# A change to a kernel

A Trainium2 kernel in Tile. Each change is traced through the code before it is run; then its result is given, and at the end why.

## The inputs

From the reference program:

~~~python
kernel_name = 'mk_cond_resid_d2_seqx_r2_6e4bb0'
_drawn_inputs = setup_inputs
def setup_inputs(seed: int=0):
    np.random.seed(seed)
    _w = jnp.asarray
    def _rec_inputs():
        import jax
        import jax.numpy as jnp
        _rk = jax.random.key(seed)
        x = -1.528e-05 + 0.9999 * jax.random.normal(jax.random.fold_in(_rk, 1), (128, 128, 512), jnp.float32)
        _lenS = 128 - jax.random.randint(jax.random.fold_in(_rk, 7), (128,), 0, max(1, 128 // 4) + 1, jnp.int32)
        _lenS2 = 128 - jax.random.randint(jax.random.fold_in(_rk, 8), (128,), 0, max(1, 128 // 4) + 1, jnp.int32)
        cond_1024 = -0.00608245 + 1.00131 * jax.random.normal(jax.random.fold_in(_rk, 11), (128, 512), jnp.float32)
        return (x, cond_1024)
    x, cond_1024 = _rec_inputs()
    def _L0_cond_setup():
        import jax, jax.numpy as jnp
        import numpy as np
        LATENT = 512
        key = jax.random.key(seed)
        k1, k2, k3, k4 = jax.random.split(key, 4)
        B, T, D = (64, 256, LATENT)
        h_t = jax.random.normal(k1, (B, D), dtype=jnp.float32)
        z = jax.random.normal(k2, (B, T, D), dtype=jnp.float32)
        bound = 1.0 / np.sqrt(2 * D)
        W = jax.random.uniform(k3, (D, 2 * D), minval=-bound, maxval=bound, dtype=jnp.float32)
        b = jax.random.uniform(k4, (D,), minval=-bound, maxval=bound, dtype=jnp.float32)
        alpha = jnp.full((D,), 0.1, dtype=jnp.float32)
        return {'h_t': h_t, 'z': z, 'W': W, 'b': b, 'alpha': alpha}
    _L0_cond_all = _L0_cond_setup()
    _L0_cond_in = {k: v for k, v in _L0_cond_all.items() if k in ('W', 'b', 'alpha')}
    del _L0_cond_all
    def _L1_cond_setup():
        import jax, jax.numpy as jnp
        import numpy as np
        N, T, D, H = (64, 256, 512, 512)
        key = jax.random.key(seed)
        k1, k2, k3, k4 = jax.random.split(key, 4)
        x = jax.random.normal(k1, (N, T, D), dtype=jnp.float32)
        h0 = jax.random.normal(k2, (N, H), dtype=jnp.float32)
        Wx = jax.random.normal(k3, (D, H), dtype=jnp.float32) / jnp.sqrt(jnp.float32(D))
        Wh = jax.random.normal(k4, (H, H), dtype=jnp.float32) / jnp.sqrt(jnp.float32(H))
        b = jnp.zeros((H,), dtype=jnp.float32)
        return {'x': x, 'h0': h0, 'Wx': Wx, 'Wh': Wh, 'b': b}
    _L1_cond_all = _L1_cond_setup()
    _L1_cond_in = {k: v for k, v in _L1_cond_all.items() if k in ('Wx', 'Wh', 'b')}
    del _L1_cond_all
    return {'x': x, 'cond_1024': cond_1024, 'L0_cond_W': _L0_cond_in['W'], 'L0_cond_b': _L0_cond_in['b'], 'L0_cond_alpha': _L0_cond_in['alpha'], 'L1_cond_Wx': _L1_cond_in['Wx'], 'L1_cond_Wh': _L1_cond_in['Wh'], 'L1_cond_b': _L1_cond_in['b']}
def setup_inputs(seed=0):
    import zlib
    import numpy as np
    out = dict(_drawn_inputs(seed))
    spreads = {'L0_cond_alpha': (0.10000000149011612, 0.6), 'L1_cond_b': (0.0, 0.1)}
    factors = {'L0_cond_b': 26.719}
    for name, (base, spread) in spreads.items():
        noise = np.random.default_rng([zlib.crc32(name.encode()), seed]).standard_normal(out[name].shape)
        drawn = base * np.exp(spread * noise) if base else spread * noise
        out[name] = jnp.asarray(drawn.astype(out[name].dtype))
    for name, factor in factors.items():
        out[name] = (out[name] * factor).astype(out[name].dtype)
    return out
~~~

## The kernel

This version passes the check below.

~~~python
from contextlib import ExitStack
import concourse.bass as bass
import concourse.tile as tile
from concourse import mybir
from concourse._compat import with_exitstack
F32 = mybir.dt.float32
AF = mybir.ActivationFunctionType
ALU = mybir.AluOpType
@with_exitstack
def kernel_body(
    ctx: ExitStack,
    tc: tile.TileContext,
    x: bass.AP,
    cond: bass.AP,
    w0: bass.AP,
    b0: bass.AP,
    alpha: bass.AP,
    wx1: bass.AP,
    wh1: bass.AP,
    b1: bass.AP,
    out: bass.AP,
):
    nc = tc.nc
    N, T, D = x.shape
    P = 128
    C = D // P
    Q = 4
    S = 32
    G = 4
    H = G // 2
    NG = T // G
    LAG = 2 * G
    assert N == P and D == Q * C * S and T % G == 0
    const = ctx.enter_context(tc.tile_pool(name="const", bufs=1))
    xpool = ctx.enter_context(tc.tile_pool(name="xpool", bufs=6))
    opool = ctx.enter_context(tc.tile_pool(name="opool", bufs=3))
    tpool = ctx.enter_context(tc.tile_pool(name="tpool", bufs=5))
    spool = ctx.enter_context(tc.tile_pool(name="spool", bufs=1))
    cpool = ctx.enter_context(tc.tile_pool(name="cpool", bufs=2))
    hpool = ctx.enter_context(tc.tile_pool(name="hpool", bufs=2))
    work = ctx.enter_context(tc.tile_pool(name="work", bufs=2))
    psum = ctx.enter_context(tc.tile_pool(name="psum", bufs=1, space=bass.MemoryType.PSUM))
    plan = []
    def at(time, fn, *args):
        plan.append((time, len(plan), fn, args))
    STATE, PRODUCT = 3.57, 1.73
    start, clock = [], 17.0
    for t in range(T + LAG + 4):
        start.append(clock)
        g, k = divmod(t, G)
        of_step = 1 if k == G - 1 else 2
        layers = (t < T) + (t >= LAG)
        groups = (g + 1 < NG) + (1 <= g <= NG)
        busy = STATE * layers + PRODUCT * of_step * groups + (STATE if t < G - 1 else 0.0)
        clock += max(busy, STATE + (3.0 if t < T else 0.7))
    x_in = {}
    x_view = x.rearrange("(a i) t (q r) -> t q i a r", i=S, q=Q)
    o_view = out.rearrange("(a i) t (q r) -> t q i a r", i=S, q=Q)
    both = (nc.sync, nc.scalar)
    def load_x(t, engine=nc.sync):
        x_in[t] = xpool.tile([P, C, P], F32, tag="x", name=f"x_{t}")
        for q in range(Q):
            engine.dma_start(out=x_in[t][q * S : (q + 1) * S], in_=x_view[t, q])
    def store(t, o):
        for q in range(Q):
            engine = both[q % 2] if t == T - 1 else nc.sync
            engine.dma_start(out=o_view[t, q], in_=o[q * S : (q + 1) * S])
    w_in = {}
    def load_w0(h, name):
        view = w0.rearrange("(a i) (h q r) -> h q i a r", i=S, h=2, q=Q)[h]
        tile_ = tpool.tile([P, C, G, P], F32, tag="T", name=f"{name}_in")
        w_in[name] = tile_.rearrange("p a m r -> p (a m) r")
        for q in range(Q):
            both[q % 2].dma_start(out=w_in[name][q * S : (q + 1) * S], in_=view[q])
    def load_w1(w, name):
        view = w.rearrange("(q c j) n -> q j c n", q=Q, c=C)
        tile_ = tpool.tile([P, C, G, P], F32, tag="T", name=f"{name}_in")
        w_in[name] = tile_.rearrange("p c m r -> p c (m r)")
        for q in range(Q):
            nc.sync.dma_start(out=w_in[name][q * S : (q + 1) * S], in_=view[q])
    rows = const.tile([P, S], F32, tag="rows", name="rows")
    per_feature = const.tile([P, S], F32, tag="per_feature", name="per_feature")
    leak = const.tile([P, C], F32, tag="leak", name="leak")
    cond_in = work.tile([P, C, P], F32, tag="s", name="cond_in")
    condT = const.tile([P, C, P], F32, tag="condT", name="condT")
    def load_small():
        nc.gpsimd.memset(rows, 0.0)
        cond_view = cond.rearrange("(a i) (q r) -> q i a r", i=S, q=Q)
        for q in range(Q):
            nc.gpsimd.dma_start(out=cond_in[q * S : (q + 1) * S], in_=cond_view[q])
        for i, v in enumerate((b0, alpha, b1)):
            view = v.rearrange("(q c j) -> q c j", q=Q, c=C)
            for q in range(Q):
                nc.gpsimd.dma_start(
                    out=rows[q * S + i * C : q * S + i * C + C], in_=view[q]
                )
    def small_vectors():
        nc.vector.transpose(per_feature, rows)
        nc.vector.tensor_scalar(leak, per_feature[:, C : 2 * C], -1.0, 1.0, ALU.mult, ALU.add)
    def from_natural(dst, src):
        nc.vector.transpose(
            dst.rearrange("p c (a i) -> p c a i", i=S), src.rearrange("p a (c j) -> p c a j", j=S)
        )
    def to_natural(dst, src):
        nc.vector.transpose(
            dst.rearrange("p a (c j) -> p c a j", j=S), src.rearrange("p c (a i) -> p c a i", i=S)
        )
    def transpose_w0(w_T, name, kc):
        nc.vector.transpose(
            w_T[:, kc].rearrange("p m (q i) -> p m q i", i=S),
            w_in[name].rearrange("p (q m) (c j) -> p c m q j", q=Q, j=S)[:, kc],
        )
    def permute_w1(w_P, name, kc):
        nc.scalar.copy(
            w_P[:, kc].rearrange("p m (q j) -> p m q j", q=Q),
            w_in[name][:, kc].rearrange("p (q m j) -> p m q j", q=Q, m=C),
        )
    class Layer:
        def __init__(self, name, bias):
            self.name, self.bias = name, bias
            self.sums, self.kept, self.bank, self.pre, self.state = {}, {}, {}, {}, {}
            self.w = const.tile([P, C, C, P], F32, tag=f"w{name}", name=f"w{name}")
            self.wh = const.tile([P, C, C, P], F32, tag=f"wh{name}", name=f"wh{name}")
            self.right = {1: self.block(0, 0), 2: self.block(1, 0), 3: self.block(1, 1)}
            for i in (4, 5, 6, 7):
                self.right[i] = const.tile([P, 2, 2, P], F32, tag=f"w{name}{i}", name=f"w{name}{i}")
        def block(self, k, n):
            return self.w[:, 2 * k : 2 * k + 2, 2 * n : 2 * n + 2, :]
        def combine_weights(self, i, eng):
            r, b = self.right, self.block
            one, two = {
                5: (b(0, 1), b(0, 0)), 6: (b(1, 1), r[5]), 7: (b(1, 1), b(0, 1)), 4: (b(1, 0), r[6])
            }[i]
            eng.tensor_tensor(r[i], one, two, ALU.subtract)
        def act(self, g, i, k):
            return ring[g][:, 2 * k : 2 * k + 2, H * i : H * i + H, :]
        def add_up(self, g, i):
            n, a, s = self.name, lambda i, k: self.act(g, i, k), self.sums
            s[g, i] = spool.tile([P, 2, H, P], F32, tag=f"s{n}_{i}", name=f"s{n}_{g}_{i}")
            if i == 1:
                nc.gpsimd.tensor_tensor(s[g, i], a(1, 0), a(1, 1), ALU.add)
            else:
                one, two = {
                    2: (s[g, 1], a(0, 0)), 3: (a(0, 0), a(1, 0)), 4: (a(0, 1), s.get((g, 2)))
                }[i]
                nc.gpsimd.tensor_tensor(s[g, i], one, two, ALU.subtract)
        def left(self, g, i):
            if i in (1, 2, 4):
                return self.act(g, *{1: (0, 0), 2: (0, 1), 4: (1, 1)}[i])
            return self.sums[g, {5: 1, 6: 2, 7: 3, 3: 4}[i]]
        def multiply(self, g, i, tag, first):
            if first:
                self.bank[tag] = psum.tile(
                    [P, 2, H * P], F32, tag=f"ps{tag}{self.name}", name=f"ps{tag}{self.name}_{g}_{i}"
                )
            ps, a, w = self.bank[tag], self.left(g, i), self.right[i]
            for m in range(2):
                for c in range(2):
                    nc.tensor.matmul(
                        ps[:, m], w[:, c, m, :], a[:, c],
                        start=first and m == 0 and c == 0, stop=c == 1, skip_group_check=True,
                    )
        def evacuate(self, dst, tag, half):
            for m in range(2):
                f = 2 * half + m
                nc.scalar.activation(
                    dst[:, m].rearrange("p h b -> p (h b)"), self.bank[tag][:, m], AF.Identity,
                    bias=self.bias[:, f : f + 1],
                )
        def keep(self, g, i, tag, half):
            s = spool.tile([P, 2, H, P], F32, tag=f"k{self.name}_{i}", name=f"k{self.name}_{g}_{i}")
            self.evacuate(s, tag, half)
            self.kept[i] = s
        def result(self, g, i, half):
            self.pre[g, i, half] = cpool.tile(
                [P, 2, H, P], F32, tag=f"c{self.name}_{i}{half}", name=f"c{self.name}_{g}_{i}{half}",
                bufs=1 + i,
            )
            return self.pre[g, i, half]
        def add(self, g, i, half, tag, kept):
            flat = lambda s: s.rearrange("p m h b -> p m (h b)")
            nc.vector.tensor_tensor(
                flat(self.result(g, i, half)), self.bank[tag], flat(self.kept[kept]), ALU.add
            )
        def last(self, g):
            self.evacuate(self.result(g, 1, 0), "x", 0)
        def products(self, g, k, time):
            if not 0 <= g < NG:
                return time
            for i, tag, first, fn, args in (
                ((1, "x", True, self.keep, (g, "p1", "x", 0)),
                 (5, "v", True, self.keep, (g, "p5", "v", 1))),
                ((6, "x", False, self.keep, (g, "u2", "x", 1)),
                 (3, "v", False, self.add, (g, 0, 1, "v", "u2"))),
                ((7, "x", False, self.add, (g, 1, 1, "x", "p5")),
                 (2, "v", True, self.add, (g, 0, 0, "v", "p1"))),
                ((4, "x", False, self.last, (g,)),),
            )[k]:
                at(time, self.multiply, g, i, tag, first)
                time += PRODUCT
                at(time + 0.05, fn, *args)
            return time
        def from_inputs(self, t, half):
            g, k = divmod(t, G)
            return self.pre[g, k // H, half][:, :, k % H]
        def state_bank(self, t, half):
            self.state[t, half] = psum.tile(
                [P, 2, P], F32, tag=f"ps{half}{self.name}", name=f"ps{half}{self.name}_{t}"
            )
            return self.state[t, half]
        def seed(self, t, half):
            nc.scalar.copy(self.state_bank(t, half), self.from_inputs(t, half))
        def state_product(self, t, half, h):
            alone = (t, half) not in self.state
            ps = self.state_bank(t, half) if alone else self.state[t, half]
            for m in range(2):
                for c in range(C):
                    nc.tensor.matmul(
                        ps[:, m], self.wh[:, c, 2 * half + m, :], h[t - 1][:, c],
                        start=alone and m == 0 and c == 0, stop=c == C - 1, skip_group_check=True,
                    )
        def input_product(self, t):
            g, k = divmod(t, G)
            ps = [self.state_bank(t, half) for half in range(2)]
            for c in range(C):
                for m in range(C):
                    nc.tensor.matmul(
                        ps[m // 2][:, m % 2], self.w[:, c, m, :], ring[g][:, c, k],
                        start=c == 0 and m % 2 == 0, stop=False, skip_group_check=True,
                    )
    L0, L1 = Layer("a", per_feature[:, 0:C]), Layer("b", per_feature[:, 2 * C : 3 * C])
    ring = {}
    h0, h1, s0 = {-1: condT}, {-1: condT}, {}
    two = (slice(0, 2), slice(2, 4))
    def prepare_x(t):
        g, k = divmod(t, G)
        if k == 0:
            ring[g] = tpool.tile([P, C, G, P], F32, tag="T", name=f"T_{g}")
        from_natural(ring[g][:, :, k, :], x_in.pop(t))
    def at_of(t):
        g, k = divmod(t, G)
        return ring[g][:, :, k]
    def gate0(t, i):
        if i == 0:
            s0[t] = work.tile([P, C, P], F32, tag="s", name=f"s_{t}")
            h0[t] = hpool.tile([P, C, P], F32, tag="h0", name=f"h0_{t}")
        ps = L0.state.pop((t, i))
        if t < G:
            for m in range(2):
                f = 2 * i + m
                nc.scalar.activation(s0[t][:, f], ps[:, m], AF.Sigmoid, bias=L0.bias[:, f : f + 1])
        else:
            nc.scalar.activation(s0[t][:, two[i]], ps, AF.Sigmoid)
    def mix0(t, i):
        s = s0[t]
        nc.vector.tensor_tensor(s[:, two[i]], s[:, two[i]], at_of(t)[:, two[i]], ALU.mult)
        for m in (2 * i, 2 * i + 1):
            nc.vector.scalar_tensor_tensor(
                s[:, m], h0[t - 1][:, m], leak[:, m : m + 1], s[:, m], ALU.mult, ALU.add
            )
    def tanh0(t, i):
        nc.scalar.activation(h0[t][:, two[i]], s0[t][:, two[i]], AF.Tanh)
    def residual(t, i, h):
        r = at_of(t)[:, two[i]]
        nc.gpsimd.tensor_tensor(r, r, h[t][:, two[i]], ALU.add)
    def tanh1(t, i):
        if i == 0:
            h1[t] = hpool.tile([P, C, P], F32, tag="h1", name=f"h1_{t}")
        ps = L1.state.pop((t, i))
        if t == 0:
            first = work.tile([P, 2, P], F32, tag="first", name=f"first_{i}")
            nc.vector.tensor_tensor(first, ps, L1.from_inputs(t, i), ALU.add)
            ps = first
        nc.scalar.activation(h1[t][:, two[i]], ps, AF.Tanh)
    def finish(t):
        o = opool.tile([P, C, P], F32, tag="o", name=f"o_{t}")
        to_natural(o, at_of(t))
        store(t, o)
    at(0.0, load_small)
    at(0.1, load_x, 0)
    at(0.2, load_w0, 1, "wz")
    at(0.3, load_w0, 0, "wh0")
    at(0.4, load_x, 1, nc.scalar)
    for n, t in enumerate((4, 5, 6, 7)):
        at(0.5 + 0.01 * n, load_x, t)
    at(8.0, prepare_x, 0)
    at(8.01, load_x, 2)
    at(8.02, load_w1, wx1, "wx")
    at(8.03, load_w1, wh1, "wh1")
    for kc in range(C):
        at(8.5 + 0.7 * kc, transpose_w0, L0.w, "wz", kc)
    at(11.5, L0.input_product, 0)
    at(13.0, from_natural, condT, cond_in)
    at(13.1, small_vectors)
    for kc in range(C):
        at(13.5 + 0.7 * kc, transpose_w0, L0.wh, "wh0", kc)
    at(17.0, prepare_x, 1)
    at(17.01, load_x, 3)
    for n, t in enumerate((4, 5)):
        at(17.1 + 0.7 * n, prepare_x, t)
    for n, i in enumerate((5, 7, 6, 4)):
        at(start[0] + (5.0, 9.0, 9.7, 10.4)[n], L0.combine_weights, i, nc.vector)
    for n, t in enumerate((6, 7)):
        at(start[0] + 6.5 + 0.7 * n, prepare_x, t)
    for n, i in enumerate((1, 2, 4, 3)):
        at(start[0] + 8.0 + 1.3 * n, L0.add_up, 1, i)
    at(start[1] + 1.0, prepare_x, 2)
    at(start[2] + 1.0, prepare_x, 3)
    for kc in range(C):
        at(start[2] + 6.0 + 1.5 * kc, permute_w1, L1.w, "wx", kc)
        at(start[5] + 5.0 + 1.5 * kc, permute_w1, L1.wh, "wh1", kc)
    for n, i in enumerate((5, 6, 7, 4)):
        at(start[3] + 3.0 + 1.3 * n, L1.combine_weights, i, nc.gpsimd)
    for t in range(T + LAG):
        g, k = divmod(t, G)
        now = start[t]
        if t + 3 * G < T + G and t + 2 * G < T:
            at(now + 0.01, load_x, t + 2 * G)
        if t < T:
            for i in range(2):
                end = now + STATE * (1 + i) / 2
                at(now + STATE * i / 2, L0.state_product, t, i, h0)
                at(end + 0.05, gate0, t, i)
                at(end + 0.5, mix0, t, i)
                at(end + 1.75, tanh0, t, i)
                if t + 1 >= G and t + 1 < T:
                    at(end + 2.2, L0.seed, t + 1, i)
                at(end + 2.3, residual, t, i, h0)
            now += STATE
        if t < G - 1:
            at(now + 0.6, L0.input_product, t + 1)
            now += STATE
        u = t - LAG
        if u >= 0:
            for i in range(2):
                end = now + STATE * (1 + i) / 2
                at(now + STATE * i / 2, L1.state_product, u, i, h1)
                at(end + 0.05, tanh1, u, i)
                if u + 1 < T:
                    at(end + 0.5, L1.seed, u + 1, i)
                at(end + 0.6, residual, u, i, h1)
            at(end + 1.4, finish, u)
            now += STATE
        now = L0.products(g + 1, k, now)
        now = L1.products(g - 1, k, now)
        if t + LAG < T:
            at(0.45 * start[t] + 0.55 * start[t + 1], prepare_x, t + LAG)
        if k == G - 1:
            a, b, c = start[t + 1], start[t + 2], start[t + 3]
            for i, due0, due1 in (
                (1, a - 0.25 * (a - start[t]), max(a - 0.12 * (a - start[t]), start[t] + STATE + 2.4)),
                (2, a + 0.07 * (b - a), a + 0.2 * (b - a)),
                (4, a + 0.55 * (b - a), a + 0.65 * (b - a)),
                (3, b + 0.45 * (c - b), b + 0.55 * (c - b)),
            ):
                if g + 2 < NG:
                    at(due0, L0.add_up, g + 2, i)
                if g < NG:
                    at(due1, L1.add_up, g, i)
    with tc.manual_schedule():
        for _, _, fn, args in sorted(plan, key=lambda p: p[:2]):
            fn(*args)
_INS = [
    "x", "cond_1024", "L0_cond_W", "L0_cond_b", "L0_cond_alpha",
    "L1_cond_Wx", "L1_cond_Wh", "L1_cond_b",
]
_OUTS = [((128, 128, 512), "float32")]
def kernel(**inputs):
    import numpy as _np
    import concourse.bacc as _bacc
    import concourse.tile as _tile
    from concourse import mybir as _mybir
    from concourse.bass_utils import run_bass_kernel_spmd as _run
    nc = _bacc.Bacc("TRN2", target_bir_lowering=False, num_devices=1)
    arrays, args = {}, []
    for name in _INS:
        a = _np.ascontiguousarray(inputs[name])
        arrays[f"in_{name}_dram"] = a
        args.append(nc.dram_tensor(f"in_{name}_dram", a.shape, _mybir.dt.from_np(a.dtype), kind="ExternalInput").ap())
    for i, (shape, dtype) in enumerate(_OUTS):
        dt = _mybir.dt.from_np(_np.dtype(dtype))
        args.append(nc.dram_tensor(f"out_{i}_dram", shape, dt, kind="ExternalOutput").ap())
    with _tile.TileContext(nc) as tc:
        kernel_body(tc, *args)
    r = _run(nc, [arrays], core_ids=[0])
    got = tuple(r.results[0][f"out_{i}_dram"] for i in range(len(_OUTS)))
    return got[0]
~~~

## The check

Each version is built for the chip and then run in the instruction-level simulator with its race detector on. The run must end, and the outputs must be finite and agree with the reference within bounds. A version can fail by a data race, a semaphore race, a deadlock, NaN or inf, wrong values, a read of memory that it has not written, or a refusal by the build. The simulator fills memory that was never written with NaN and refuses most reads of bytes that still belong to an earlier tile. Tile gives a tile its slot at its first write; tiles of one tag take their slots in the order in which the code first writes them, while other ready work may be reordered; a deadlock over slots is found when the kernel is built.

## Change 1, to the kernel above

~~~diff
--- before.py
+++ after.py
@@ -44,14 +44,16 @@
     def at(time, fn, *args):
         plan.append((time, len(plan), fn, args))
     STATE, PRODUCT = 3.57, 1.73
-    start, clock = [], 17.0
+    def share(t):
+        g, k = divmod(t, G)
+        return (((), (0, 1), (2, 3), (4, 5, 6)) if g == 0 else ((0, 1), (2, 3), (4, 5), (6,)))[k]
+    start, clock = [], 15.0
     for t in range(T + LAG + 4):
         start.append(clock)
-        g, k = divmod(t, G)
-        of_step = 1 if k == G - 1 else 2
+        g = t // G
         layers = (t < T) + (t >= LAG)
         groups = (g + 1 < NG) + (1 <= g <= NG)
-        busy = STATE * layers + PRODUCT * of_step * groups + (STATE if t < G - 1 else 0.0)
+        busy = STATE * layers + PRODUCT * len(share(t)) * groups + (STATE if t < G - 1 else 0.0)
         clock += max(busy, STATE + (3.0 if t < T else 0.7))
     x_in = {}
     x_view = x.rearrange("(a i) t (q r) -> t q i a r", i=S, q=Q)
@@ -184,18 +186,20 @@
             )
         def last(self, g):
             self.evacuate(self.result(g, 1, 0), "x", 0)
-        def products(self, g, k, time):
+        def products(self, g, places, time):
             if not 0 <= g < NG:
                 return time
-            for i, tag, first, fn, args in (
-                ((1, "x", True, self.keep, (g, "p1", "x", 0)),
-                 (5, "v", True, self.keep, (g, "p5", "v", 1))),
-                ((6, "x", False, self.keep, (g, "u2", "x", 1)),
-                 (3, "v", False, self.add, (g, 0, 1, "v", "u2"))),
-                ((7, "x", False, self.add, (g, 1, 1, "x", "p5")),
-                 (2, "v", True, self.add, (g, 0, 0, "v", "p1"))),
-                ((4, "x", False, self.last, (g,)),),
-            )[k]:
+            order = (
+                (1, "x", True, self.keep, (g, "p1", "x", 0)),
+                (5, "v", True, self.keep, (g, "p5", "v", 1)),
+                (6, "x", False, self.keep, (g, "u2", "x", 1)),
+                (3, "v", False, self.add, (g, 0, 1, "v", "u2")),
+                (7, "x", False, self.add, (g, 1, 1, "x", "p5")),
+                (2, "v", True, self.add, (g, 0, 0, "v", "p1")),
+                (4, "x", False, self.last, (g,)),
+            )
+            for place in places:
+                i, tag, first, fn, args = order[place]
                 at(time, self.multiply, g, i, tag, first)
                 time += PRODUCT
                 at(time + 0.05, fn, *args)
@@ -277,35 +281,35 @@
         to_natural(o, at_of(t))
         store(t, o)
     at(0.0, load_small)
-    at(0.1, load_x, 0)
-    at(0.2, load_w0, 1, "wz")
+    at(0.1, load_w0, 1, "wz")
+    at(0.2, load_x, 0)
     at(0.3, load_w0, 0, "wh0")
     at(0.4, load_x, 1, nc.scalar)
     for n, t in enumerate((4, 5, 6, 7)):
         at(0.5 + 0.01 * n, load_x, t)
-    at(8.0, prepare_x, 0)
-    at(8.01, load_x, 2)
-    at(8.02, load_w1, wx1, "wx")
-    at(8.03, load_w1, wh1, "wh1")
+    at(7.0, prepare_x, 0)
+    at(7.01, load_x, 2)
     for kc in range(C):
-        at(8.5 + 0.7 * kc, transpose_w0, L0.w, "wz", kc)
-    at(11.5, L0.input_product, 0)
-    at(13.0, from_natural, condT, cond_in)
-    at(13.1, small_vectors)
+        at(7.5 + 0.7 * kc, transpose_w0, L0.w, "wz", kc)
+    at(10.0, L0.input_product, 0)
+    at(10.1, from_natural, condT, cond_in)
     for kc in range(C):
-        at(13.5 + 0.7 * kc, transpose_w0, L0.wh, "wh0", kc)
-    at(17.0, prepare_x, 1)
-    at(17.01, load_x, 3)
+        at(10.5 + 0.7 * kc, transpose_w0, L0.wh, "wh0", kc)
+    at(14.0, small_vectors)
+    at(14.1, prepare_x, 1)
+    at(14.11, load_x, 3)
+    at(14.12, load_w1, wx1, "wx")
+    at(14.13, load_w1, wh1, "wh1")
     for n, t in enumerate((4, 5)):
-        at(17.1 + 0.7 * n, prepare_x, t)
-    for n, i in enumerate((5, 7, 6, 4)):
-        at(start[0] + (5.0, 9.0, 9.7, 10.4)[n], L0.combine_weights, i, nc.vector)
+        at(14.2 + 0.1 * n, prepare_x, t)
     for n, t in enumerate((6, 7)):
-        at(start[0] + 6.5 + 0.7 * n, prepare_x, t)
+        at(start[0] + 6.0 + 0.1 * n, prepare_x, t)
+    for n, i in enumerate((5, 6, 4, 7)):
+        at(start[0] + 6.5 + 0.1 * n, L0.combine_weights, i, nc.vector)
     for n, i in enumerate((1, 2, 4, 3)):
-        at(start[0] + 8.0 + 1.3 * n, L0.add_up, 1, i)
-    at(start[1] + 1.0, prepare_x, 2)
-    at(start[2] + 1.0, prepare_x, 3)
+        at(start[0] + 6.7 + 0.1 * n, L0.add_up, 1, i)
+    at(start[0] + 7.0, prepare_x, 2)
+    at(start[1] + 7.0, prepare_x, 3)
     for kc in range(C):
         at(start[2] + 6.0 + 1.5 * kc, permute_w1, L1.w, "wx", kc)
         at(start[5] + 5.0 + 1.5 * kc, permute_w1, L1.wh, "wh1", kc)
@@ -324,7 +328,8 @@
                 at(end + 0.5, mix0, t, i)
                 at(end + 1.75, tanh0, t, i)
                 if t + 1 >= G and t + 1 < T:
-                    at(end + 2.2, L0.seed, t + 1, i)
+                    due = start[G] - 1.5 + 0.4 * i if t == G - 1 else end + 2.2
+                    at(due, L0.seed, t + 1, i)
                 at(end + 2.3, residual, t, i, h0)
             now += STATE
         if t < G - 1:
@@ -341,9 +346,11 @@
                 at(end + 0.6, residual, u, i, h1)
             at(end + 1.4, finish, u)
             now += STATE
-        now = L0.products(g + 1, k, now)
-        now = L1.products(g - 1, k, now)
-        if t + LAG < T:
+        now = L0.products(g + 1, share(t), now)
+        now = L1.products(g - 1, share(t), now)
+        if t < G:
+            at((start[2] + 1.0, start[2] + 6.5, start[3] + 0.5, start[3] + 5.8)[t], prepare_x, t + LAG)
+        elif t + LAG < T:
             at(0.45 * start[t] + 0.55 * start[t + 1], prepare_x, t + LAG)
         if k == G - 1:
             a, b, c = start[t + 1], start[t + 2], start[t + 3]
~~~

### Trace

1. The diff, hunk by hunk.
- Hunk 1: `share(t)` gives the product places of a step; `clock` starts at 15.0; `busy` uses `len(share(t))`. Only the list `start` changes, and so plan order.
- Hunk 2: `products` takes `places` into a flat `order`. It touches PSUM tags `psx`/`psv`, the `k…` tiles and the `c…` tiles.
- Hunk 3: the prologue is reordered: loads of `x`, `w0`, `w1`; `prepare_x` 0 to 7; `input_product(0)`; `condT`; `small_vectors`; the L0 `combine_weights` and `add_up(1, i)`. It touches tag `T` (5 slots), tag `x` (6 slots), `r[4..7]` and `s…`.
- Hunk 4: `L0.seed(4, i)` moves to `start[G] - 1.5 + 0.4 * i`, on banks `ps0a`/`ps1a`.
- Hunk 5: the two `products` calls take `share(t)`, and `prepare_x(8..11)` gets fixed times.

2. Clock. For t=0, `share` is empty, so busy = 3.57 + 3.57 = 7.14 and start[1] = 22.14. For t=1 and t=2, busy = 3.57 + 2·1.73 + 3.57 = 10.60, giving start[2] = 32.74 and start[3] = 43.34. For t=3, busy = 3.57 + 3·1.73 = 8.76, so start[4] = 52.10. From t=4, `share` has 2, 2, 2, 1 places, as the old `of_step` counted. The largest index read is start[138], at t=135, and the list holds 140. The removed local `k` in this loop has no reader left.

3. Are all seven products of group 1 still made, in the same order? Places 0,1 run at t=1, 2,3 at t=2 and 4,5,6 at t=3. `order` flattens the old table entry for entry. Later groups take (0,1), (2,3), (4,5), (6,), which is the old split exactly. The L1 call at g=0 has group -1 and returns at `if not 0 <= g < NG`. Nothing is skipped.

4. Does the denser step t=3 replace a bank before its reader? `now` is 46.91. Place 4 multiplies into `x` at 46.91, with its `add` at 48.69. Place 5 opens a new `v` at 48.64; the last reader of the old `v` is place 3's `add` at t=2. Its own `add` is at 50.42. Place 6 goes to `x` with `first` False at 50.37, after place 4's read at 48.69, and `last` reads at 52.15. The next new `psxa` tile is at t=4, at 52.10 + 3.57 = 55.67. `self.bank[tag]` names the intended tile at each read.

5. Does the moved seed find its input? `seed(4, 0)` runs at 50.6 and reads `pre[1, 0, 0]`, created by place 5's `add` at 50.42. `seed(4, 1)` at 51.0 reads `pre[1, 0, 1]`, created by place 3 at t=2. Had the old due time `end + 2.2` = 47.33 been kept, half 0 would have looked up a missing key; the new `due` avoids that. The new bank tiles follow `gate0(3, 1)` at 43.34 + 3.57 + 0.05 = 46.96, the last reader of the old ones. `state_product(4, 0)` comes at 52.10, so `alone` is False.

6. Do the matmuls after that ScalarE seed add to it? The Trainium skill's PSUM page says ScalarE writes leave the `has_written` bits alone, and a matmul without the first flag adds where the bit is set. `input_product(3)` starts each bank once (`c == 0 and m % 2 == 0`) and then writes both halves `m % 2`, setting bits on all 256 columns used. No other start hits those banks before `state_product(4)`. The seed is added to.

7. The first inputs. `wz` is loaded at 0.1 and `x_0` at 0.2. `prepare_x(0)` at 7.0 writes `ring[0]`; `transpose_w0` runs at 7.5, 8.2, 8.9 and 9.6; `input_product(0)` is at 10.0. All four kc slices of `L0.w` and column k=0 precede it. `condT` is written at 10.1, `L0.wh` at 10.5 to 12.6, and `per_feature` and `leak` at 14.0. Their first readers are `state_product(0)` at 15.0, and `gate0(0, 0)` and `mix0(0, 0)` later.

8. Input products 1 to 3 are at start[t] + 4.17: 19.17, 26.31 and 36.91. Their inputs are prepared at 14.1, 22.0 and start[1] + 7 = 29.14. Each bank re-use follows `gate0(t, 1)` at start[t] + 3.62. Residuals touch only column k of their own step, already read. Closed.

9. Slots of tag `T`, in first-write order: `wz` 0.1, `wh0` 0.3, T_0 7.0, `wx` 14.12, `wh1` 14.13, T_1 14.2, T_2 33.74. Five are live at 14.13 at most. T_1 needs one release, and `wz` is last read at 9.6. T_2 needs another, and `wh0` is last read at 12.6. T_3 comes after 52.10, with `wx` last read at 32.74 + 10.5 = 43.24. T_4 comes within t=8, after the `wh1` permutes ending at start[5] + 9.5. Is start[5] + 9.5 before that? Step t=5 alone lasts 10.49, so yes. T_5 at t=12 follows `finish(3)` at t=11. Every release is earlier in the plan than the write needing it, so no slot cycle arises.

10. Slots of tag `x`: x_0, x_1, x_4 to x_7 fill six. x_2 at 7.01 follows `prepare_x(0)` at 7.0; x_3 at 14.11 follows `prepare_x(1)` at 14.1. x_8 at 15.01 has the slots of x_4 and x_5, freed at 14.2 and 14.3. At 22.15, x_9 finds 6, 7 and 2 also gone. x_10 is loaded at 32.75 and x_11 at 43.35.

11. Are x_8 to x_11 loaded before their new `prepare_x`? These run at 33.74, 39.24, 43.84 and 49.14, against loads at 15.01, 22.15, 32.75 and 43.35. The dictionary `x_in` holds each key. The first reader of columns 2 and 3 of T_2 is `add_up(2, 1)` at 52.10 - 2.19 = 49.91, after 49.14. This is the narrowest gap in the plan, and it holds.

12. Weight combinations on VectorE. The order is now 5, 6, 4, 7 at 21.5, 21.6, 21.7, 21.8. r6 reads r5, r4 reads r6, and r7 reads only blocks. The first use is place 1 at t=1, after 29.28. `add_up(1, i)` in order 1, 2, 4, 3 starts at 21.7, after x_6 and x_7 are prepared at 21.0 and 21.1; s4 reads s2, already written. Correct.

13. L1 around group 0: `add_up(0, 1)` is at max(51.05, 49.31) = 51.05, after `residual(3, 1)` at 49.21. `combine_weights` of L1 begins at 46.34, after the `wx` permute at 43.24. T_1 is read by place 6 at 50.37, before the first residual on it at t=4. The `s…` tiles of group 1 have their last reader, place 4 using s3, at 46.91; the group 2 writes follow their own readers.

14. Operands and space. No new tile, tag or shape appears; PSUM still has the eight tags psx, psv, ps0, ps1 for a and b, one bank each. No instruction changes engine, and no explicit wait was removed.

15. Weighing. The riskiest new access is the seed of step 4 reading `pre[1, 0, 0]`, closed by `due = start[G] - 1.5 + 0.4 * i` falling at 50.6 against the `add` at 50.42. Next is `add_up(2, 1)` at 49.91 after `prepare_x(11)` at 49.14. All traced orders hold, so the forecast is a pass, with residual doubt only over how slots are handled at build.

Verdict before the run: it passes the check (chance of passing: 94 in 100).

### Result

The version passed the check. It also gave the right result on a Trainium2 chip.

## Why change 1 passed

A near version read memory that it had not written, or went out of bounds:

~~~text
RuntimeError: Attempt to read data for sbuf tensor T_2_344 (id: 47) accessed memory that's potentially conflicting with
  - wh0_in_128 (line 73, id: 25)
~~~

From that version to this one:

~~~diff
--- before.py
+++ after.py
@@ -350,5 +350,5 @@
         now = L1.products(g - 1, share(t), now)
         if t < G:
-            at(start[t + 1] + 7.5, prepare_x, t + LAG)
+            at((start[2] + 1.0, start[2] + 6.5, start[3] + 0.5, start[3] + 5.8)[t], prepare_x, t + LAG)
         elif t + LAG < T:
             at(0.45 * start[t] + 0.55 * start[t + 1], prepare_x, t + LAG)
~~~

The place most likely to break is the first write of columns 2 and 3 of `T_2`. `add_up(2, 1)` for L0 adds `a(1, 0)` and `a(1, 1)`, which are columns 2 and 3 of `ring[2]`, filled by `prepare_x(10)` and `prepare_x(11)`. Its plan time is 52.10 - 0.25 · 8.76 = 49.91. The passing line puts those two transposes at `start[3] + 0.5` = 43.84 and `start[3] + 5.8` = 49.14, so both are written into the program before the read.

The near version used `start[t + 1] + 7.5`: 29.64, 40.24, 50.84 and 59.60 for x_8 to x_11. Columns 2 and 3 then came after the read at 49.91. `T_2` had already taken its slot with its first column, and the message says that slot had been `wh0_in`: the read met bytes still marked as that earlier tile's. The message names the two tiles but not the instruction; `add_up(2, 1)` is the likely reader, being the first in plan order to read those columns.

The deciding rule comes from the code and the check's own statement: the plan is emitted in order of time, and a read must follow the write of its bytes in that order. The chip gave the right result for the passing version; the near version on the chip is not run.

The trace in hindsight. Step 11 decided it: it sets `prepare_x(11)` at 49.14 against `add_up(2, 1)` at 49.91, the very order that the near version breaks. One phrase there is false: "This is the narrowest gap in the plan". That gap is 0.77, while step 5's own seed at 50.6 follows its `add` at 50.42 by 0.18. The other times recount correctly. The result settles the closing doubt about "how slots are handled at build", and the near message, naming `wh0_in` under `T_2`, agrees with the slot order of step 9. No step rested on a left-out line.

To carry over. When a change sets by hand the times at which parts of a tile are written, work out each time in numbers and compare the last part's write with the first read of that part, not with the tile's first write.
